# A change to a kernel

A Trainium2 kernel in raw Bass. Each change is traced through the code before it is run; then its result is given, and at the end why.

## The inputs

From the reference program:

~~~python
kernel_name = 'mk_decoder_preln_d2_seqx_r8_617a9c'
~~~

The reference program's inputs, by name, type and shape:

~~~text
x: float32 [8, 256, 128]
ctx_1024: float32 [8, 256, 128]
mask_SxS2_ik0: int32 [256, 256]
L0_attn_A_real: float32 [128]
L0_attn_A_imag: float32 [128]
L0_attn_B: float32 [128, 128]
L0_attn_C: float32 [128, 128]
L0_xattn_Wq: float32 [128, 128]
L0_xattn_bq: float32 [128]
L0_xattn_Wk: float32 [128, 128]
L0_xattn_bk: float32 [128]
L0_xattn_Wv: float32 [128, 128]
L0_xattn_bv: float32 [128]
L0_xattn_Wo: float32 [128, 128]
L0_xattn_bo: float32 [128]
L0_ffn_Wg: float32 [128, 128]
L0_ffn_bg: float32 [128]
L0_ffn_We: float32 [8, 128, 128]
L0_ffn_be: float32 [8, 128]
L1_attn_bv_q: float32 [128]
L1_attn_bv_k: float32 [128]
L1_attn_bv_v: float32 [128]
L1_xattn_Wq: float32 [128, 128]
L1_xattn_bq: float32 [128]
L1_xattn_Wk: float32 [128, 128]
L1_xattn_bk: float32 [128]
L1_xattn_Wv: float32 [128, 128]
L1_xattn_bv: float32 [128]
L1_xattn_Wo: float32 [128, 128]
L1_xattn_bo: float32 [128]
L1_ffn_Wg: float32 [8, 128]
L1_ffn_W1: float32 [8, 256, 128]
L1_ffn_W2: float32 [8, 128, 256]
L1_ffn_W3: float32 [8, 256, 128]
~~~

## The kernel

This version passes the check below. Parts that the changes do not touch are left out, as marked.

~~~python
from contextlib import ExitStack
import concourse.bass as bass
from concourse import mybir
ALU = mybir.AluOpType
ACT = mybir.ActivationFunctionType
AX = mybir.AxisListType
F32 = mybir.dt.float32
BF16 = mybir.dt.bfloat16
I32 = mybir.dt.int32
U32 = mybir.dt.uint32
P = 128
B, S, D = 8, 256, 128
NT = B * S // P
H, HD = 16, 8
E = 8
HID = 256
CAP = B * S // E
LANES = 4
ROUNDS = B // LANES
NLN = 6
SCALE = 1.0 / float(HD) ** 0.5
BIG = -1.0e30
DT = 0.01
SPLITS = 6
MROW = SPLITS * HD
KROWS = MROW + 3
NTILE = 16
NQUAD = 4
def decoder(nc, a, out):
    ctx = ExitStack()
    with ctx:
        def sb(name, shape, dt=F32):
            return ctx.enter_context(nc.sbuf_tensor(name, shape, dt))
        def sem(name):
            return ctx.enter_context(nc.semaphore(name))
        def lanes(name, shape, dt=F32):
            return [sb(f"{name}{p}", shape, dt) for p in range(LANES)]
        def bank(name):
            return ctx.enter_context(nc.psum_tensor(name, [P, 512], F32))
        score_ps = [bank(f"score_ps{i}") for i in range(2)]
        st_ps = [bank(f"st_ps{i}") for i in range(2)]
        lane_ps = [bank(f"lane_ps{i}") for i in range(2)]
        o_ps, t_ps = bank("o_ps"), bank("t_ps")
        quad_ps = [o_ps, t_ps]
        banks = score_ps + st_ps + lane_ps + [o_ps, t_ps]
        work_ps = lane_ps + quad_ps
        value_ps = st_ps + score_ps
        def turn_bank(i):
            return (lane_ps + score_ps)[i % 4]
        def out_ps(p):
            return lane_ps[p % 2] if p < LANES - 1 else score_ps[0]
        ident = sb("ident", [P, P])
        identb = sb("identb", [P, P], BF16)
        ones = sb("ones", [P, P])
        iota_rev = sb("iota_rev", [P, P])
        iota16 = sb("iota16", [P, 16])
        tokp = sb("tokp", [P, 2])
        tilec = sb("tilec", [P, NT])
        digits = sb("digits", [P, 3], I32)
        halfmask = sb("halfmask", [P, 384])
        selb = sb("selb", [E, E, P], BF16)
        blockb = sb("blockb", [P, P], BF16)
        below = sb("below", [P, P])
        emask = sb("emask", [P, E])
        wT = sb("wT", [P, 10, P])
        WQ, WK, WV, WO, SB, SC = 0, 2, 4, 6, 8, 9
        w_hash = sb("w_hash", [P, P])
        w_exp = sb("w_exp", [P, E, P])
        b_exp = sb("b_exp", [E, P])
        rows = sb("rows", [1, 5, P])
        cols = sb("cols", [P, 12])
        CQ, CK, CAR, CAI, CSQ, CSK = 0, 2, 4, 5, 6, 7
        sgn = sb("sgn", [P, 4])
        svb = sb("svb", [P, P])
        wg_pad = sb("wg_pad", [P, 248])
        w1n = sb("w1n", [P, 2 * E, P])
        w3n = sb("w3n", [P, 2 * E, P])
        w2n = sb("w2n", [P, E, HID])
        mask = sb("mask", [P, 2, S])
        mbar = sb("mbar", [P, 2, S])
        mbias = sb("mbias", [P, 2, S], BF16)
        blockf = sb("blockf", [P, P])
        er, ei = sb("er", [P, S]), sb("ei", [P, S])
        esin = ei
        t1, t2 = sb("t1", [P, S]), sb("t2", [P, S])
        rdec = sb("rdec", [P, S])
        sv = sb("sv", [P, 32])
        x_all = sb("x_all", [P, NT, D])
        z6 = sb("z6", [P, NT, D])
        nat = z6[:, 0:10, :]
        stat = lanes("stat", [P, 2, 6])
        mv = lanes("mv", [P, 2, 2])
        rstd = lanes("rstd", [P, 8])
        z = lanes("z", [P, 2, D])
        zT = lanes("zT", [P, S])
        probs_all = sb("probs_all", [P, 16, S])
        probs = [probs_all[:, 2 * i:2 * i + 2, :] for i in range(8)]
        zm = [probs_all[:, 0:E, :], probs_all[:, E:2 * E, :]]
        wa = [probs_all[:, 4 * p:4 * p + 2, :] for p in range(LANES)]
# ... lines 100 to 106 left out
        qst_all = sb("qst_all", [P, LANES * 8, S], BF16)
        qst = [qst_all[:, 8 * p:8 * p + 8, :] for p in range(LANES)]
        vx = [lanes(f"vx{l}_", [P, 2, H, 9]) for l in range(2)]
        mvx = lanes("mvx", [P, 2, H, 9])
# ... lines 111 to 113 left out
        mrest = lanes("mrest", [H, S])
        maski = probs[0].bitcast(I32)
        stmp = probs_all[:, 2, :]
        wg_nat = probs_all[0:E, 3, 0:P]
# ... lines 118 to 148 left out
        V, DB, F = uthr[:, 0:1], uthr[:, 1:2], uthr[:, 2:5]
# ... lines 150 to 169 left out
        def dram(name, shape, dt):
            return nc.dram_tensor(name, shape, dt, kind="Internal").ap()
# ... lines 172 to 188 left out
        k_stored = [sem(f"k_stored{p}") for p in range(LANES)]
        k_stacked = [sem(f"k_stacked{p}") for p in range(LANES)]
        ln_stats, ln_rstd, z_ready = sem("ln_stats"), sem("ln_rstd"), sem("z_ready")
        zT_psum, zT_ready = sem("zT_psum"), sem("zT_ready")
        w_psum, scan_done, h_ready = sem("w_psum"), sem("scan_done"), sem("h_ready")
        y_psum, resid = sem("y_psum"), sem("resid")
        q_psum, q_split = sem("q_psum"), sem("q_split")
        q_stored = [sem(f"q_stored{p}") for p in range(LANES)]
        q_stacked = [sem(f"q_stacked{p}") for p in range(LANES)]
        s_psum, s_maxed = sem("s_psum"), sem("s_maxed")
        mT_psum, m_split = sem("mT_psum"), sem("m_split")
        m_neg, emx_ready = sem("m_neg"), sem("emx_ready")
        m_stored = [sem(f"m_stored{p}") for p in range(LANES)]
        m_stacked = [sem(f"m_stacked{p}") for p in range(LANES)]
        st_psum, exp_done = sem("st_psum"), sem("exp_done")
        pv_done, o_evac = sem("pv_done"), sem("o_evac")
        t_psum, norm_done = sem("t_psum"), sem("norm_done")
        attT_psum, attT_ready = sem("attT_psum"), sem("attT_ready")
        lg_psum, lg_copied, lg_max, lg_exp = sem("lg_psum"), sem("lg_copied"), sem("lg_max"), sem("lg_exp")
        hot_ready, hotT_psum, hotT_ready = sem("hot_ready"), sem("hotT_psum"), sem("hotT_ready")
        bc_psum, zm_ready = sem("bc_psum"), sem("zm_ready")
        sign_ready, qb_ready, sg_psum = sem("sign_ready"), sem("qb_ready"), sem("sg_psum")
        tanh_done, aw_ready = sem("tanh_done"), sem("aw_ready")
        rows_out = sem("rows_out")
        zT6_psum, zT6_ready, gate_psum = sem("zT6_psum"), sem("zT6_ready"), sem("gate_psum")
        cmax_ready, cmaxT_psum, m8_ready, mbc_psum = sem("cmax_ready"), sem("cmaxT_psum"), sem("m8_ready"), sem("mbc_psum")
        nm_ready, gate_exp = sem("nm_ready"), sem("gate_exp")
        cnt_ready, tot_psum = sem("cnt_ready"), sem("tot_psum")
        ties_ready, ties_psum = sem("ties_ready"), sem("ties_psum")
        sel_ready, sel_psum = sem("sel_ready"), sem("sel_psum")
        pos_ready, pos_psum = sem("pos_ready"), sem("pos_psum")
# ... lines 220 to 229 left out
        def nth(r, p, n=1, k=None):
            return (LANES * r + p) * n + (n if k is None else k)
        def nth_ln(r, i, p):
            return r * NLN * LANES + i * LANES + p + 1
        def nth_zp(r, i, p):
            return r * (NLN - 1) * LANES + i * LANES + p + 1
        def y_no(r, i, p):
            return (r * 5 + i) * LANES + p + 1
        def tile_no(r, l, p, u):
            return ((r * 2 + l) * LANES + p) * NTILE + u
        def wait(eng, s, v):
            if isinstance(v, int) and v <= 0:
                return
            eng.wait_ge(s, v)
        AHEAD = ((0, 6), (6, 11), (11, 16), (16, 16))
        def head_at(h):
            return 64 * (h // 8), h % 8
        def xs(r, p):
            return x_all[:, bass.ds(2 * (LANES * r + p), 2), :] if not isinstance(r, int) else \
                x_all[:, 2 * (LANES * r + p):2 * (LANES * r + p) + 2, :]
        def z6s(r, p):
            t = 2 * (LANES * r + p)
            return z6[:, bass.ds(t, 2), :] if not isinstance(r, int) else z6[:, t:t + 2, :]
        def rounds(eng, body):
            body(0)
            for r in range(1, ROUNDS):
                body(r)
        turn = [([nat[:, i, :] for i in range(4 * j, 4 * j + 4)], wT[:, 4 * j:4 * j + 4, :]) for j in range(2)]
        turn.append(([nat[:, 8, :], nat[:, 9, :]], wT[:, 8:10, :]))
        NTURN = len(turn)
        turn_moe = []
        for src, dst in ((w1n, w1T), (w3n, w3T)):
            turn_moe += [([src[:, i, :] for i in range(4 * j, 4 * j + 4)], dst[:, 4 * j:4 * j + 4, :]) for j in range(4)]
        turn_moe += [([w2n[:, 2 * j + i // 2, P * (i % 2):P * (i % 2) + P] for i in range(4)],
                      w2T[:, 4 * j:4 * j + 4, :]) for j in range(4)]
        AHEAD_E = 3
        DIGITS = [(b, 2) for b in range(29, 0, -2)] + [(0, 1)]
        N_SMALL = 15 + 4 + 6 + 4
        @block.sync
        def _(sp):
            small = [
                (nat[:, WQ, :], a["L0_xattn_Wq"]), (nat[:, WQ + 1, :], a["L1_xattn_Wq"]),
                (nat[:, WK, :], a["L0_xattn_Wk"]), (nat[:, WK + 1, :], a["L1_xattn_Wk"]),
                (nat[:, WV, :], a["L0_xattn_Wv"]), (nat[:, WV + 1, :], a["L1_xattn_Wv"]),
                (nat[:, WO, :], a["L0_xattn_Wo"]), (nat[:, WO + 1, :], a["L1_xattn_Wo"]),
                (nat[:, SB, :], a["L0_attn_B"]), (nat[:, SC, :], a["L0_attn_C"]),
                (w_hash[:, :], a["L0_ffn_Wg"]), (w_exp[:, :, :], a["L0_ffn_We"].rearrange("e d f -> d e f")),
                (b_exp[:, :], a["L0_ffn_be"]), (wg_nat, a["L1_ffn_Wg"]),
                (maski, a["mask_SxS2_ik0"].rearrange("(t p) k -> p t k", p=P)),
            ]
            for i, n in enumerate(("L0_xattn_bq", "L1_xattn_bq", "L0_xattn_bk", "L1_xattn_bk")):
# ... lines 281 to 293 left out
            K_PARTS, Q_PARTS = ((0, 0, 0), (1, 1), (2,)), ((0, 1, 2), (0, 1), (0,))
            def store_parts(p, scr, plan, s):
                slot = 0
                for run in plan:
                    n = len(run)
                    src = parts[p][:, run[0]:run[0] + 1, :].to_broadcast([P, n, S]) if run[0] == run[-1] else \
                        parts[p][:, 0:n, :]
                    sp.dma_start(scr[slot:slot + n].rearrange("s p n -> p s n"), src).then_inc(s, 16)
                    slot += n
            def load_stack(dst, scr, s):
                rows_ = scr.rearrange("s (d e t) n -> e (s d) t n", d=HD, e=2)
                for e in range(2):
                    sp.dma_start(dst[64 * e:64 * e + MROW, :, :], rows_[e]).then_inc(s, 16)
            def stack_q(r, l, p):
                sp.wait_ge(q_stored[p], 16 * 3 * (2 * r + l + 1))
                load_stack(qst[p], qscr[p], q_stacked[p])
            def body(r):
                for p in range(LANES):
# ... lines 312 to 323 left out
                for l in range(2):
# ... lines 325 to 330 left out
                    for p in range(LANES):
# ... lines 332 to 334 left out
                        for e in range(2):
                            sp.dma_start(qst[p][64 * e + MROW:64 * e + KROWS, :, :],
                                         mscr[p][8 * e:8 * e + 8].rearrange("t j n -> j t n")).then_inc(m_stacked[p], 16)
            rounds(sp, body)
# ... lines 339 to 350 left out
        def _(pool):
            n = [0]
            def step(ins):
                n[0] += 1
                ins.then_inc(pool_step, 1)
                pool.wait_ge(pool_step, n[0])
# ... lines 357 to 361 left out
            pool.memset(wg_pad[:, :], 0.0)
            pool.tensor_copy(identb[:, :], ident[:, :]).then_inc(pool_const, 1)
            for p in range(LANES):
                for l in range(2):
# ... lines 366 to 403 left out
            def norm(r, i, p):
                pool.wait_ge(ln_stats, nth_ln(r, i, p))
                pool.tensor_scalar(rstd[p][:, 6:8], mv[p][:, :, 0], -1.0, None, ALU.mult)
                step(pool.tensor_scalar(rstd[p][:, 0:2], mv[p][:, :, 1], 1e-5, None, ALU.add))
                ins = pool.tensor_tensor(rstd[p][:, 2:4], rstd[p][:, 0:2], rstd[p][:, 4:6], ALU.pow)
                if i != 3:
                    step(ins)
                    ins = pool.tensor_tensor(rstd[p][:, 6:8], rstd[p][:, 6:8], rstd[p][:, 2:4], ALU.mult)
                ins.then_inc(ln_rstd, 1)
            def split(r, p):
                pool.wait_ge(k_raw, nth(r, p))
                if r > 0:
                    pool.wait_ge(q_stored[p], 16 * 3 * 2 * r)
                src = ytmp[p][:, :]
                step(pool.tensor_copy(parts[p][:, 0, :], src))
                step(pool.tensor_tensor(rest[p][:, :], src, parts[p][:, 0, :], ALU.subtract))
                step(pool.tensor_copy(parts[p][:, 1, :], rest[p][:, :]))
                pool.tensor_tensor(parts[p][:, 2, :], rest[p][:, :], parts[p][:, 1, :], ALU.subtract).then_inc(k_split[0], 1)
            def body(r):
                for i in range(NLN):
                    for p in range(LANES):
                        norm(r, i, p)
                    if i == 0:
                        for p in range(LANES):
                            split(r, p)
                    if i == 1 and r == 0:
                        constants()
            rounds(pool, body)
            def gather(e):
                for k in (2 * e, 2 * e + 1):
                    pool.indirect_dma_start(out=xg[:, k, :], out_offset=None, in_=zrows[:, :],
                                            in_offset=bass.IndirectOffsetOnAxis(ap=ids[:, k:k + 1], axis=0)
                                            ).then_inc(gathered[k], 16)
            def scatter(e):
                pool.wait_ge(y_ready, e + 1)
                if e > 0:
                    pool.wait_ge(scattered[0], 16 * e)
                    pool.wait_ge(scattered[1], 16 * e)
                for i in range(2):
                    k = 2 * e + i
                    pool.indirect_dma_start(out=out.rearrange("b s d -> (b s) d"),
                                            out_offset=bass.IndirectOffsetOnAxis(ap=ids[:, k:k + 1], axis=0),
                                            in_=ysc[e % 2][:, i, :], in_offset=None, compute_op=ALU.add,
                                            ).then_inc(scattered[i], 16)
# ... lines 448 to 456 left out
        def _(act):
            def copy(o, i):
                return act.activation(o, i, ACT.Copy)
# ... lines 460 to 472 left out
            def norm_apply(r, i, p):
                o = z6s(r, p) if i == NLN - 1 else z[p]
                act.wait_ge(ln_rstd, nth_ln(r, i, p))
                for t in range(2):
                    ins = act.activation(o[:, t, :], xs(r, p)[:, t, :], ACT.Identity, bias=rstd[p][:, 6 + t:7 + t],
                                         scale=rstd[p][:, 2 + t:3 + t])
                ins.then_inc(z_ready, 1)
            def zt(r, i, p):
                act.wait_ge(zT_psum, nth_zp(r, i, p))
                copy(zT[p][:, :], work_ps[p][:, 0:S]).then_inc(zT_ready, 1)
            def exps(r, l, p, v):
                n = tile_no(r, l, p, v)
                act.wait_ge(st_psum, n + 1)
                wait(act, pv_done, (n // 4 if isinstance(n, int) else quad_no(r, l, p, v // 4)) - 1)
                act.activation(probs[v % 8][:, :, :], st_ps[v % 2][:, :], ACT.Exp, scale=SCALE).then_inc(exp_done, 1)
            def quad_no(r, l, p, q):
                return ((r * 2 + l) * LANES + p) * NQUAD + q
            def evac(r, l, p, q):
                n = quad_no(r, l, p, q)
                act.wait_ge(pv_done, n + 1)
                wait(act, t_psum, n - 1)
                copy(oT[q % 2][:, :], quad_ps[q % 2][:, 0:S]).then_inc(o_evac, 1)
            def turned_out(r, l, p):
                act.wait_ge(attT_psum, r * 2 * LANES + l * LANES + p + 1)
                copy(attT[p], out_ps(p)[:, 0:S]).then_inc(attT_ready, 1)
            def body(r):
# ... lines 499 to 503 left out
                def vals(p, l):
                    act.wait_ge(v_psum, r * 2 * LANES + l * LANES + p + 1)
                    copy(vx[l][p][:, :, :, 0:HD],
                         value_ps[p][:, 0:S].rearrange("p (t h d) -> p t h d", h=H, d=HD)).then_inc(v_ready, 1)
# ... lines 508 to 520 left out
                for l in range(2):
# ... lines 522 to 548 left out
                    for p in range(LANES):
                        if l == 1:
                            act.wait_ge(m_neg, nth(r, p))
                            act.activation(emx[p][:, :, :], emx[p][:, :, :], ACT.Exp).then_inc(emx_ready, 1)
                        for q in range(NQUAD):
                            for i in range(4):
                                exps(r, l, p, 4 * q + i)
                            if q == 0 and p > 0:
                                turned_out(r, l, p - 1)
                            if q >= 1:
                                evac(r, l, p, q - 1)
                        if p == LANES - 1:
                            for pp in range(LANES - 1):
                                norm_apply(r, 2 + 3 * l, pp)
                        evac(r, l, p, NQUAD - 1)
                    turned_out(r, l, LANES - 1)
                    norm_apply(r, 2 + 3 * l, LANES - 1)
# ... lines 566 to 574 left out
            def turned_in(e):
                act.wait_ge(xgT_psum, e + 1)
                copy(xgT[:, 2 * e:2 * e + 2, :], lane_ps[e % 2][:, 0:S]).then_inc(xgT_ready, 1)
            def gated(e):
                act.wait_ge(up_psum, e + 1)
                if e >= 2:
                    act.wait_ge(hT_ready, e - 1)
                act.activation(act1[e % 2], score_ps[e % 2][:, :], ACT.Tanh, scale=0.5).then_inc(tanh1_done, 1)
                act.wait_ge(ws_added, e + 1)
                act.activation(wslot[:, 2 * e:2 * e + 2], wlog[:, 2 * e:2 * e + 2], ACT.Exp).then_inc(wslot_ready, 1)
# ... lines 585 to 590 left out
        def _(pe):
# ... lines 592 to 604 left out
            pe.wait_ge(dve_setup, 1)
            for kt in range(2):
                for qt in range(2):
                    ins = tr(t_ps[:, S * kt + P * qt:S * kt + P * qt + P], mask[:, qt, P * kt:P * kt + P], ident[:, :])
            ins.then_inc(setup_ps, 1)
            pe.wait_ge(setup_act, NTURN)
            pe.wait_ge(dve_setup, 2)
            def quad_no(r, l, p, q):
                return ((r * 2 + l) * LANES + p) * NQUAD + q
            def zt(r, i, p):
                pe.wait_ge(z_ready, nth_ln(r, i, p))
                for t in range(2):
                    ins = tr(work_ps[p][:, P * t:P * t + P], z[p][:, t, :], ident[:, :])
                ins.then_inc(zT_psum, 1)
            def score_tile(r, l, p, u):
                n = tile_no(r, l, p, u)
                if u == 0:
                    if l == 0 and p == 0:
                        pe.wait_ge(mv_ready, LANES * (r + 1))
                    pe.wait_ge(q_stacked[p], 16 * 2 * (2 * r + l + 1))
                    if l == 0:
                        pe.wait_ge(k_stacked[p], 16 * 4 * (r + 1))
                wait(pe, s_maxed, n - 1)
                qt, pair = u // 8, u % 8
                for i in range(2):
                    r0, t = head_at(2 * pair + i)
                    ins = mm(score_ps[u % 2][:, S * i:S * i + S], qst[p][r0:r0 + MROW, t, P * qt:P * qt + P],
                             kst[l][p][r0:r0 + MROW, t, :], start=True, stop=True)
                ins.then_inc(s_psum, 1)
            def st_tile(r, l, p, v):
                n = tile_no(r, l, p, v)
                if v == 0:
                    pe.wait_ge(m_stacked[p], 16 * 2 * (2 * r + l + 1))
                wait(pe, exp_done, n - 1)
                pair, kt = v // 2, v % 2
                if l == 1:
                    mm(st_ps[v % 2][:, :], identb[:, :], mbias[:, kt, :].unsqueeze(1).to_broadcast([P, 2, S]),
                       start=True, stop=False)
                for i in range(2):
                    r0, t = head_at(2 * pair + i)
                    ins = mm(st_ps[v % 2][:, S * i:S * i + S], kst[l][p][r0:r0 + KROWS, t, P * kt:P * kt + P],
                             qst[p][r0:r0 + KROWS, t, :], start=(l == 0), stop=(l == 0 or i == 1))
                ins.then_inc(st_psum, 1)
            def values(r, l, p, q):
                n = quad_no(r, l, p, q)
                pe.wait_ge(exp_done, 4 * n + 4)
                if p == 0 and q == 0:
                    pe.wait_ge(q_split, (2 * r + l) * LANES + LANES)
                wait(pe, norm_done, n - 1)
                for kt in range(2):
                    for j in range(4):
                        h = 4 * q + j
                        ins = mm(quad_ps[q % 2][32 * j:32 * j + 9, 0:S], vx[l][p][:, kt, h, :],
                                 probs[(4 * q + 2 * (j // 2) + kt) % 8][:, j % 2, :], start=(kt == 0), stop=(kt == 1),
                                 skip_group_check=True)
                ins.then_inc(pv_done, 1)
            def turn_out(r, l, p, q):
                n = quad_no(r, l, p, q)
                pe.wait_ge(o_evac, n + 1)
                for t in range(2):
                    ins = tr(quad_ps[q % 2][:, S + P * t:S + P * t + P], oT[q % 2][:, P * t:P * t + P], ident[:, :])
                ins.then_inc(t_psum, 1)
            def project(ps, lhs, w, brow, done):
                for t in range(2):
                    y = ps[:, S + P * t:S + P * t + P]
                    mm(y, ones[0:1, :], rows[0:1, brow, :], start=True, stop=False)
                    ins = mm(y, lhs[:, P * t:P * t + P], w, start=False, stop=True)
                ins.then_inc(done, 1)
            def body(r):
                for p in range(LANES):
                    wait(pe, z_ready, nth_ln(r - 1, NLN - 1, p) if not isinstance(r, int) or r > 0 else 0)
                    pe.wait_ge(ctx_ld[p], 16 * (r + 1))
                    for t in range(2):
                        ins = tr(work_ps[p][:, P * t:P * t + P], ctx_in[p][:, t, :], ident[:, :])
                    ins.then_inc(ctxT_psum, 1)
                def keys(p, l):
                    mm(work_ps[p][:, S:2 * S], wT[:, WK + l, :], ctxT[p], start=True, stop=True).then_inc(k_psum, 1)
                def vals(p, l):
                    for t in range(2):
                        v = value_ps[p][:, P * t:P * t + P]
                        mm(v, ones[0:1, :], rows[0:1, l, :], start=True, stop=False)
                        ins = mm(v, ctxT[p][:, P * t:P * t + P], wT[:, WV + l, :], start=False, stop=True)
                    ins.then_inc(v_psum, 1)
# ... lines 688 to 699 left out
                for p in range(LANES):
# ... lines 701 to 703 left out
                    for qt in range(2):
                        for kt in range(2):
                            ins = mm(value_ps[p][:, 144 * qt:144 * qt + 144].rearrange("p (h d) -> p h d", d=9),
                                     mbar[:, kt, P * qt:P * qt + P], vx[1][p][:, kt, :, 0:9], start=(kt == 0), stop=(kt == 1))
                    ins.then_inc(mv_psum, 1)
                for p in range(LANES):
# ... lines 710 to 730 left out
            def nth_zt(r, i, p):
                return r * (NLN - 2) * LANES + (i - (1 if i > 3 else 0)) * LANES + p + 1
            def maxima(r, l, p):
                pe.wait_ge(s_maxed, tile_no(r, l, p, NTILE - 1) + 1)
                for t in range(2):
                    ins = tr(lane_ps[p % 2][0:H, P * t:P * t + P], mx[p][:, t, :], ident[:, :])
                ins.then_inc(mT_psum, 1)
            def turn_attention(r, l, p):
                pe.wait_ge(norm_done, quad_no(r, l, p, NQUAD - 1) + 1)
                for t in range(2):
                    ins = tr(out_ps(p)[:, P * t:P * t + P], att[p][:, t, :], ident[:, :])
                ins.then_inc(attT_psum, 1)
            def project_attention(r, l, p):
                pe.wait_ge(attT_ready, r * 2 * LANES + l * LANES + p + 1)
                project(out_ps(p), attT[p], wT[:, WO + l, :], 2 + l, y_psum)
            def attend(r, l, p):
                for q in range(NQUAD):
                    u, end = AHEAD[q]
                    for i in range(4):
                        st_tile(r, l, p, 4 * q + i)
                        while p + 1 < LANES and u < end - (3 - i) * (end - AHEAD[q][0]) // 4:
                            score_tile(r, l, p + 1, u)
                            u += 1
# ... lines 754 to 793 left out
            def spread(r, p):
                pe.wait_ge(hotT_ready, nth(r, p))
                for e in range(E):
                    if p > 0 and e % 2 == 0:
                        pe.wait_ge(zm_ready, nth(r, p - 1, E // 2, e // 2 + 1))
                    ins = mm(banks[e // 2][:, S * (e % 2):S * (e % 2) + S], selb[:, e, :], hotTb[p],
                             start=True, stop=True)
                    if e % 2 == 1:
                        ins.then_inc(bc_psum, 1)
            def sign_attention(r):
                for p in range(LANES):
                    zt(r, 3, p)
                for p in range(LANES):
                    pe.wait_ge(qb_ready, nth(r, p))
                    mm(work_ps[p][:, 0:S], kb[p][:, 0:P], qb[p][:, :], start=True, stop=True)
                    mm(work_ps[p][:, S:S + P], kb[p][:, P:S], qb[p][:, P:S], start=True, stop=True).then_inc(sg_psum, 1)
                for p in range(LANES):
                    pe.wait_ge(aw_ready, nth(r, p))
                    mm(work_ps[p][:, S:S + P], aw[p][:, 0:P], z[p][:, 0, :], start=True, stop=True)
                    mm(work_ps[p][:, S + P:2 * S], aw[p][:, P:S], z[p][:, 0, :], start=True, stop=False)
                    mm(work_ps[p][:, S + P:2 * S], aw[p][:, S:384], z[p][:, 1, :], start=False, stop=True).then_inc(y_psum, 1)
# ... lines 815 to 825 left out
            pe.wait_ge(cmax_ready, 1)
            tr(t_ps[0:1, 0:P], g[:, 0:1], ident[:, :]).then_inc(cmaxT_psum, 1)
            pe.wait_ge(m8_ready, 1)
            mm(t_ps[:, 128:129], m8[0:1, P:2 * P], ones[0:1, 0:1], start=True, stop=True)
            mm(t_ps[:, 136:136 + E], ones[0:1, :], m8[0:1, P:P + E], start=True, stop=True).then_inc(mbc_psum, 1)
            pe.wait_ge(ld_moe, 48)
            for step_ in range(1 + len(DIGITS)):
# ... lines 833 to 841 left out
            pe.wait_ge(ties_ready, 1)
            mm(t_ps[:, 144:145], blockf[:, :], g[:, 20:21], start=True, stop=True)
            mm(t_ps[:, 148:149], below[:, :], cum[:, P - 1:P], start=True, stop=True).then_inc(ties_psum, 1)
            pe.wait_ge(sel_ready, 1)
            mm(t_ps[:, 152:153], below[:, :], cum[:, P - 1:P], start=True, stop=True)
            mm(t_ps[:, 160:160 + E], ones[:, :], g[:, 24:24 + E], start=True, stop=True).then_inc(sel_psum, 1)
            pe.wait_ge(pos_ready, 1)
            tr(t_ps[:, 256:384], pos[:, :], ident[:, :]).then_inc(pos_psum, 1)
            pe.wait_ge(hot_tiles, 1)
            for e in range(E):
                for c in range(NT):
                    n = E * c + e
                    ins = mm(st_ps[0][0:16, 32 * e:32 * e + 32].rearrange("p (v k) -> p v k", v=2), hot_high[:, n, :],
                             place[:, :, n, :], start=(c == 0), stop=(c == NT - 1))
            ins.then_inc(id_psum, 1)
            def down(e):
                pe.wait_ge(hT_ready, e + 1)
                if e >= 2:
                    pe.wait_ge(y_ready, e - 1)
                for i in range(2):
                    for t in range(2):
                        ins = mm(quad_ps[e % 2][:, P * i:P * i + P], hT[e % 2][:, t, P * i:P * i + P],
                                 w2T[:, 2 * e + t, :], start=(t == 0), stop=(t == 1))
                ins.then_inc(down_psum, 1)
            pe.wait_ge(moe_wT, len(turn_moe))
            def turn_in(e):
                for i in range(2):
                    pe.wait_ge(gathered[2 * e + i], 16)
                if e >= 2:
                    pe.wait_ge(ws_added, e - 1)
                for i in range(2):
                    ins = tr(lane_ps[e % 2][:, P * i:P * i + P], xg[:, 2 * e + i, :], ident[:, :])
                ins.then_inc(xgT_psum, 1)
            def score_again(e):
                pe.wait_ge(xgT_ready, e + 1)
                for i in range(2):
                    ins = mm(lane_ps[e % 2][:, S + i:S + i + 1], xgT[:, 2 * e + i, :], wg_pad[:, 120 + e:121 + e],
                             start=True, stop=True)
                ins.then_inc(ws_psum, 1)
            turn_in(0)
            for e in range(E):
# ... lines 883 to 887 left out
                for t in range(2):
                    mm(score_ps[e % 2][:, S * t:S * t + S], w1T[:, 2 * e + t, :], xgT[:, 2 * e:2 * e + 2, :],
                       start=True, stop=True)
                    ins = mm(st_ps[e % 2][:, S * t:S * t + S], w3T[:, 2 * e + t, :], xgT[:, 2 * e:2 * e + 2, :],
                             start=True, stop=True)
                ins.then_inc(up_psum, 1)
# ... lines 894 to 897 left out
        def _(dve):
            n = [0]
            def link(ins):
                n[0] += 1
                ins.then_inc(dve_chain, 1)
                dve.wait_ge(dve_chain, n[0])
# ... lines 904 to 917 left out
            link(tt(v[AR], v[T2_], v[INV], ALU.mult))
            link(stt(v[AI], v[NI], 2.0, v[INV], ALU.mult, ALU.mult))
            rdt = DT ** 0.5
            link(stt(v[CR], v[DR], rdt, v[INV], ALU.mult, ALU.mult))
            link(stt(v[CI], v[NI], rdt, v[INV], ALU.mult, ALU.mult))
            link(tt(v[T0], v[AI], v[AI], ALU.mult))
            link(stt(v[T1_], v[AR], v[AR], v[T0], ALU.mult, ALU.add))
            link(ts(v[Z0], v[T1_], 0.0, None, ALU.is_equal))
            tt(v[M2], v[T1_], v[Z0], ALU.add).then_inc(tab_sq, 1)
            dve.wait_ge(setup_ps, NTURN + 2)
            dve.wait_ge(pool_const, 2)
            dve.tensor_copy(wg_pad[:, 120:128], o_ps[:, 0:E])
            dve.tensor_copy(cols[:, 0:4], o_ps[:, E:E + 4])
            dve.tensor_copy(svb[:, :], o_ps[:, 256:384])
            ts(mbar[:, :, :], t_ps[:, :].rearrange("p (t q) -> p t q", t=2), -1.0, 1.0, ALU.mult, ALU.add)
            ts(mbias[:, :, :], t_ps[:, :].rearrange("p (t q) -> p t q", t=2), -1.0, -BIG, ALU.add, ALU.mult)
            dve.wait_ge(act_setup, 1)
            tt(sgn[:, 2:3], sgn[:, 0:1], sgn[:, 1:2], ALU.mult).then_inc(dve_setup, 1)
            dve.wait_ge(dve_setup, 2)
            def quad_no(r, l, p, q):
                return ((r * 2 + l) * LANES + p) * NQUAD + q
            def norm_stats(r, i, p):
                x = xs(r, p)
                wait(dve, z_ready, nth_ln(r, i, p) - LANES)
                dve.bn_stats(stat[p][:, 0, :], x[:, 0, :])
                link(dve.bn_stats(stat[p][:, 1, :], x[:, 1, :]))
                dve.bn_aggr(mv[p][:, 0, :], stat[p][:, 0, :])
                dve.bn_aggr(mv[p][:, 1, :], stat[p][:, 1, :]).then_inc(ln_stats, 1)
            def norm_apply(r, i, p):
                x = xs(r, p)
                dve.wait_ge(ln_rstd, nth_ln(r, i, p))
                for t in range(2):
                    ins = ts(z[p][:, t, :], x[:, t, :], mv[p][:, t, 0:1], rstd[p][:, 2 + t:3 + t], ALU.subtract, ALU.mult)
                ins.then_inc(z_ready, 1)
            def residual(r, i, p, ps):
                dve.wait_ge(y_psum, y_no(r, i, p))
                link(tt(xs(r, p), xs(r, p), ps[:, S:2 * S].rearrange("p (t d) -> p t d", t=2), ALU.add))
            def split(p, src, bias, done):
                link(ts(parts[p][:, 0, :], src, bias, None, ALU.add))
                link(stt(rest[p][:, :], src, bias, parts[p][:, 0, :], ALU.add, ALU.subtract))
                link(dve.tensor_copy(parts[p][:, 1, :], rest[p][:, :]))
                tt(parts[p][:, 2, :], rest[p][:, :], parts[p][:, 1, :], ALU.subtract).then_inc(done, 1)
            def maximum(r, l, p, u):
                k = tile_no(r, l, p, u)
                qt, pair = u // 8, u % 8
                dve.wait_ge(s_psum, k + 1)
                s2 = score_ps[u % 2][:, :].rearrange("p (i k) -> p i k", i=2)
                if l == 0:
                    dve.tensor_reduce(mx[p][:, qt, 2 * pair:2 * pair + 2], s2, AX.X, ALU.max).then_inc(s_maxed, 1)
                else:
                    for i in range(2):
                        h = 2 * pair + i
                        ins = dve.tensor_tensor_reduce(junk[p][u % 2][:, i, :], s2[:, i, :], mask[:, qt, :], 1.0, -3.0e38,
                                                       ALU.mult, ALU.max, mx[p][:, qt, h:h + 1])
                    ins.then_inc(s_maxed, 1)
            def split_max(r, l, p):
                if l == 1:
                    dve.wait_ge(s_maxed, tile_no(r, l, p, NTILE - 1) + 1)
                    ts(emx[p][:, :, :], mx[p][:, :, :], -SCALE, -1.0e-9, ALU.mult, ALU.min).then_inc(m_neg, 1)
                dve.wait_ge(mT_psum, r * 2 * LANES + l * LANES + p + 1)
                src = lane_ps[p % 2][0:H, 0:S]
                link(ts(mparts[p][:, 0, :], src, -1.0, None, ALU.mult))
                link(stt(mrest[p][:, :], src, -1.0, mparts[p][:, 0, :], ALU.mult, ALU.subtract))
                link(dve.tensor_copy(mparts[p][:, 1, :], mrest[p][:, :]))
                tt(mparts[p][:, 2, :], mrest[p][:, :], mparts[p][:, 1, :], ALU.subtract).then_inc(m_split, 1)
            def normalise(r, l, p, q):
                k = quad_no(r, l, p, q)
                dve.wait_ge(t_psum, k + 1)
                wait(dve, norm_done, k - 1)
                onum, orec = onums[q % 2], orecs[q % 2]
                t4 = quad_ps[q % 2][:, S:2 * S].rearrange("p (t j c) -> p t j c", t=2, j=4)
                num, den = t4[:, :, :, 0:HD], t4[:, :, :, HD]
                if l == 1:
                    dve.wait_ge(emx_ready, nth(r, p))
                    link(tt(onum[:, :, :, :], mvx[p][:, :, 4 * q:4 * q + 4, :],
                            emx[p][:, :, 4 * q:4 * q + 4].unsqueeze(3).to_broadcast([P, 2, 4, 9]), ALU.mult))
                    link(tt(onum[:, :, :, :], t4[:, :, :, 0:9], onum[:, :, :, :], ALU.add))
                    num, den = onum[:, :, :, 0:HD], onum[:, :, :, HD]
                link(dve.reciprocal(orec[:, :, :], den))
                tt(att[p][:, :, 32 * q:32 * q + 32].rearrange("p t (j d) -> p t j d", d=HD), num,
                   orec[:, :, :].unsqueeze(3).to_broadcast([P, 2, 4, HD]), ALU.mult).then_inc(norm_done, 1)
            def attention(r, l):
                for p in range(LANES):
# ... lines 1001 to 1005 left out
                    split(p, work_ps[p][:, S:2 * S], cols[:, CQ + l:CQ + l + 1], q_split)
                for u in range(NTILE):
                    maximum(r, l, 0, u)
                split_max(r, l, 0)
                for p in range(LANES - 1):
                    if p > 0:
                        normalise(r, l, p - 1, 2)
                        normalise(r, l, p - 1, 3)
                    for q in range(NQUAD):
                        if q == 2 and p > 0:
                            residual(r, 1 + 3 * l, p - 1, out_ps(p - 1))
                        for u in range(*AHEAD[q]):
                            maximum(r, l, p + 1, u)
                        if q == 2:
                            split_max(r, l, p + 1)
                        if q >= 2:
                            normalise(r, l, p, q - 2)
                last, ln = LANES - 1, 2 + 3 * l
                normalise(r, l, last - 1, 2)
                normalise(r, l, last - 1, 3)
                residual(r, 1 + 3 * l, last - 1, out_ps(last - 1))
                normalise(r, l, last, 0)
                norm_stats(r, ln, 0)
                norm_stats(r, ln, 1)
                normalise(r, l, last, 1)
                norm_stats(r, ln, 2)
                normalise(r, l, last, 2)
                normalise(r, l, last, 3)
                residual(r, 1 + 3 * l, last, out_ps(last))
                norm_stats(r, ln, last)
            def hashed_ffn(r):
                dve.wait_ge(pool_const, 5)
                for p in range(LANES):
                    lg = lexp[p]
                    dve.wait_ge(lg_copied, nth(r, p))
                    link(dve.tensor_reduce(lmax[p][:, 0:2], lg[:, :, :], AX.X, ALU.max))
                    ts(lmax[p][:, 2:4], lmax[p][:, 0:2], -1.0, None, ALU.mult).then_inc(lg_max, 1)
                    for t in range(2):
                        ins = stt(rest[p][:, P * t:P * t + P], lg[:, t, :], lmax[p][:, t:t + 1], iota_rev[:, :],
                                  ALU.is_ge, ALU.mult)
                    link(ins)
                    link(dve.tensor_reduce(stat[p][:, 0, 0:2], rest[p][:, :].rearrange("p (t d) -> p t d", t=2),
# ... lines 1048 to 1053 left out
                def select(p):
                    dve.wait_ge(lg_exp, nth(r, p))
                    dve.reciprocal(lmax[p][:, 6:8], lmax[p][:, 4:6])
                    for j in range(E // 2):
                        dve.wait_ge(bc_psum, nth(r, p, E // 2, j + 1))
                        if j == 0 and p >= 2:
                            dve.wait_ge(y_psum, y_no(r, 2, p - 2))
                        tt(zm[p % 2][:, 2 * j:2 * j + 2, :], zT[p][:, :].unsqueeze(1).to_broadcast([P, 2, S]),
                           banks[j][:, :].rearrange("p (i k) -> p i k", i=2), ALU.mult).then_inc(zm_ready, 1)
                def finish(p):
                    dve.wait_ge(y_psum, y_no(r, 2, p))
                    for t in range(2):
                        ins = ts(ytmp[p][:, P * t:P * t + P], work_ps[p][:, S + P * t:S + P * t + P], 0.0,
                                 lmax[p][:, 6 + t:7 + t], ALU.max, ALU.mult)
                    link(ins)
                    link(tt(xs(r, p), xs(r, p), ytmp[p][:, :].rearrange("p (t d) -> p t d", t=2), ALU.add))
                    norm_stats(r, 3, p)
# ... lines 1071 to 1075 left out
            def sign_attention(r):
# ... lines 1077 to 1084 left out
                for p in range(LANES):
                    dve.wait_ge(y_psum, y_no(r, 3, p))
                    link(tt(ytmp[p][:, :].rearrange("p (t d) -> p t d", t=2),
                            work_ps[p][:, S:2 * S].rearrange("p (t d) -> p t d", t=2),
                            svb[:, :].unsqueeze(1).to_broadcast([P, 2, P]), ALU.mult))
                    link(tt(xs(r, p), xs(r, p), ytmp[p][:, :].rearrange("p (t d) -> p t d", t=2), ALU.add))
                    norm_stats(r, 4, p)
# ... lines 1092 to 1157 left out
            dve.tensor_copy(nm8[:, :], t_ps[:, 136:136 + E])
            dve.tensor_copy(g[:, 2:3], t_ps[:, 128:129]).then_inc(nm_ready, 1)
            room = float(CAP) - 0.5
            ts(eq[:, :], sc[:, :], 0.0, None, ALU.is_ge, ALU.add, accum_out=cntb[:, 0:1]).then_inc(cnt_ready, 1)
# ... lines 1162 to 1206 left out
            tt(place[:, 1, :, :].rearrange("p (c e) k -> p c (e k)", e=E), hot_low.rearrange("p (c e) k -> p c (e k)", e=E),
               tilec[:, :].unsqueeze(2).to_broadcast([P, NT, E * 16]), ALU.mult).then_inc(hot_tiles, 1)
            dve.wait_ge(id_psum, 1)
            link(dve.tensor_copy(idpair[:, :], st_ps[0][0:16, 0:32 * E]))
            pair = idpair[:, :].rearrange("p (e v k) -> p e v k", v=2, k=16)
            stt(idrows[:, :, :], pair[:, :, 1, :], float(P), pair[:, :, 0, :], ALU.mult, ALU.add).then_inc(idrows_ready, 1)
            def weigh(e):
                dve.wait_ge(down_psum, e + 1)
                dve.wait_ge(wslot_ready, e + 1)
                if e >= 2:
                    dve.wait_ge(scattered[0], 16 * (e - 1))
                    dve.wait_ge(scattered[1], 16 * (e - 1))
                for i in range(2):
                    ins = ts(ysc[e % 2][:, i, :], quad_ps[e % 2][:, P * i:P * i + P],
                             wslot[:, 2 * e + i:2 * e + i + 1], rs8[:, e:e + 1], ALU.mult, ALU.mult)
                ins.then_inc(y_ready, 1)
# ... lines 1223 to 1235 left out
_INS = ["x", "ctx_1024", "mask_SxS2_ik0", "L0_attn_A_real", "L0_attn_A_imag", "L0_attn_B", "L0_attn_C",
# ... lines 1237 to 1240 left out
def kernel(**inputs):
# ... lines 1242 to 1247 left out
    for name in _INS:
        arr = _np.ascontiguousarray(inputs[name])
        arrays[f"in_{name}"] = arr
        aps[name] = nc.dram_tensor(f"in_{name}", arr.shape, _mybir.dt.from_np(arr.dtype), kind="ExternalInput").ap()
    out = nc.dram_tensor("out", (B, S, D), F32, kind="ExternalOutput").ap()
# ... lines 1253 to 1256 left out
~~~

## The check

Each version is built for the chip and then run in the instruction-level simulator with its race detector on. The run must end, and the outputs must be finite and agree with the reference within bounds. A version can fail by a data race, a semaphore race, a deadlock, NaN or inf, wrong values, a read of memory that it has not written, or a refusal by the build. The simulator fills memory that was never written with NaN and refuses most reads of bytes that still belong to an earlier tile.

## Change 1, to the kernel above

~~~diff
--- before.py
+++ after.py
@@ -20,6 +20,7 @@
 NLN = 6
 SCALE = 1.0 / float(HD) ** 0.5
 BIG = -1.0e30
+FMAX = 3.0e38
 DT = 0.01
 SPLITS = 6
 MROW = SPLITS * HD
@@ -47,6 +48,13 @@
         value_ps = st_ps + score_ps
         def turn_bank(i):
             return (lane_ps + score_ps)[i % 4]
+        def keep(eng, p, q, kt, r, done):
+            for j in range(2):
+                v = 4 * q + 2 * j + kt
+                eng.wait_ge(exp_done, tile_no(r, 1, p, v) + 1)
+                ins = eng.tensor_tensor(probs[v % 8], probs[v % 8], pmax[:, kt, :].unsqueeze(1).to_broadcast([P, 2, S]),
+                                        ALU.min)
+            ins.then_inc(done, 1)
         def out_ps(p):
             return lane_ps[p % 2] if p < LANES - 1 else score_ps[0]
         ident = sb("ident", [P, P])
@@ -78,7 +86,8 @@
         w2n = sb("w2n", [P, E, HID])
         mask = sb("mask", [P, 2, S])
         mbar = sb("mbar", [P, 2, S])
-        mbias = sb("mbias", [P, 2, S], BF16)
+        mbias = sb("mbias", [P, S], BF16)
+        pmax = sb("pmax", [P, 2, S], BF16)
         blockf = sb("blockf", [P, P])
         er, ei = sb("er", [P, S]), sb("ei", [P, S])
         esin = ei
@@ -201,6 +210,7 @@
         m_stored = [sem(f"m_stored{p}") for p in range(LANES)]
         m_stacked = [sem(f"m_stacked{p}") for p in range(LANES)]
         st_psum, exp_done = sem("st_psum"), sem("exp_done")
+        kept_dve = sem("kept_dve")
         pv_done, o_evac = sem("pv_done"), sem("o_evac")
         t_psum, norm_done = sem("t_psum"), sem("norm_done")
         attT_psum, attT_ready = sem("attT_psum"), sem("attT_ready")
@@ -262,7 +272,7 @@
             turn_moe += [([src[:, i, :] for i in range(4 * j, 4 * j + 4)], dst[:, 4 * j:4 * j + 4, :]) for j in range(4)]
         turn_moe += [([w2n[:, 2 * j + i // 2, P * (i % 2):P * (i % 2) + P] for i in range(4)],
                       w2T[:, 4 * j:4 * j + 4, :]) for j in range(4)]
-        AHEAD_E = 3
+        AHEAD_E = 4
         DIGITS = [(b, 2) for b in range(29, 0, -2)] + [(0, 1)]
         N_SMALL = 15 + 4 + 6 + 4
         @block.sync
@@ -637,17 +647,20 @@
                     pe.wait_ge(m_stacked[p], 16 * 2 * (2 * r + l + 1))
                 wait(pe, exp_done, n - 1)
                 pair, kt = v // 2, v % 2
-                if l == 1:
-                    mm(st_ps[v % 2][:, :], identb[:, :], mbias[:, kt, :].unsqueeze(1).to_broadcast([P, 2, S]),
+                biased = l == 1 and kt == 0
+                if biased:
+                    mm(st_ps[v % 2][:, :], identb[:, :], mbias[:, :].unsqueeze(1).to_broadcast([P, 2, S]),
                        start=True, stop=False)
                 for i in range(2):
                     r0, t = head_at(2 * pair + i)
                     ins = mm(st_ps[v % 2][:, S * i:S * i + S], kst[l][p][r0:r0 + KROWS, t, P * kt:P * kt + P],
-                             qst[p][r0:r0 + KROWS, t, :], start=(l == 0), stop=(l == 0 or i == 1))
+                             qst[p][r0:r0 + KROWS, t, :], start=not biased, stop=(not biased or i == 1))
                 ins.then_inc(st_psum, 1)
             def values(r, l, p, q):
                 n = quad_no(r, l, p, q)
                 pe.wait_ge(exp_done, 4 * n + 4)
+                if l == 1:
+                    pe.wait_ge(kept_dve, nth(r, p, NQUAD, q + 1))
                 if p == 0 and q == 0:
                     pe.wait_ge(q_split, (2 * r + l) * LANES + LANES)
                 wait(pe, norm_done, n - 1)
@@ -930,7 +943,8 @@
             dve.tensor_copy(cols[:, 0:4], o_ps[:, E:E + 4])
             dve.tensor_copy(svb[:, :], o_ps[:, 256:384])
             ts(mbar[:, :, :], t_ps[:, :].rearrange("p (t q) -> p t q", t=2), -1.0, 1.0, ALU.mult, ALU.add)
-            ts(mbias[:, :, :], t_ps[:, :].rearrange("p (t q) -> p t q", t=2), -1.0, -BIG, ALU.add, ALU.mult)
+            ts(mbias[:, :], t_ps[:, 0:S], -1.0, -BIG, ALU.add, ALU.mult)
+            ts(pmax[:, :, :], t_ps[:, :].rearrange("p (t q) -> p t q", t=2), FMAX, None, ALU.mult)
             dve.wait_ge(act_setup, 1)
             tt(sgn[:, 2:3], sgn[:, 0:1], sgn[:, 1:2], ALU.mult).then_inc(dve_setup, 1)
             dve.wait_ge(dve_setup, 2)
@@ -1018,17 +1032,27 @@
                             maximum(r, l, p + 1, u)
                         if q == 2:
                             split_max(r, l, p + 1)
+                        if l == 1:
+                            keep(dve, p, q, 1, r, kept_dve)
                         if q >= 2:
                             normalise(r, l, p, q - 2)
                 last, ln = LANES - 1, 2 + 3 * l
                 normalise(r, l, last - 1, 2)
                 normalise(r, l, last - 1, 3)
+                if l == 1:
+                    keep(dve, last, 0, 1, r, kept_dve)
                 residual(r, 1 + 3 * l, last - 1, out_ps(last - 1))
+                if l == 1:
+                    keep(dve, last, 1, 1, r, kept_dve)
                 normalise(r, l, last, 0)
                 norm_stats(r, ln, 0)
                 norm_stats(r, ln, 1)
+                if l == 1:
+                    keep(dve, last, 2, 1, r, kept_dve)
                 normalise(r, l, last, 1)
                 norm_stats(r, ln, 2)
+                if l == 1:
+                    keep(dve, last, 3, 1, r, kept_dve)
                 normalise(r, l, last, 2)
                 normalise(r, l, last, 3)
                 residual(r, 1 + 3 * l, last, out_ps(last))
~~~

### Trace

1. The hunks, in order.
- `FMAX = 3.0e38`: new constant.
- `keep`: waits `exp_done`, runs an in-place `ALU.min` of `probs[v % 8]` against `pmax[:, kt, :]` broadcast to [128, 2, 256], two tiles a call, one increment of `done`.
- `mbias` shrinks to [128, 256] BF16; `pmax` [128, 2, 256] BF16 is new.
- New semaphore `kept_dve`.
- `AHEAD_E` 3 to 4.
- `st_tile`: the bias matmul stays only for `l == 1, kt == 0`; `start` and `stop` follow `biased`; banks `st_ps[0]`, `st_ps[1]`.
- `values`: waits `kept_dve` for `l == 1`.
- DVE setup: `mbias` from `t_ps[:, 0:S]`, `pmax` from all of `t_ps`.
- DVE `attention`: four `keep` calls per lane, `kt = 1`, for `l == 1`.

2. Do the counts of `kept_dve` agree? DVE calls `keep` in order p = 0..3, q = 0..3: 16 increments a round. PE waits `nth(r, p, 4, q + 1) = (4r + p)*4 + q + 1`. For (0,0,0): 1. For (0,2,1): 10. For (1,3,3): 32, the total over two rounds. One engine increments, in queue order, on the second `min`; the counts match.

3. Are the indices right? `keep` touches v = 4q+1 and 4q+3, slots 1, 3 for even q and 5, 7 for odd q. `values` reads `probs[(4 * q + 2 * (j // 2) + kt) % 8]`, the same slots for `kt = 1`. `st_tile` sets `kt = v % 2`, so odd v is key tile 1. `t_ps[:, S*kt + P*qt ...]` holds the transposed mask, so `pmax[:, 1, :]` is [key, query] of key tile 1, the layout of `probs`. `t_ps[:, 0:S]` is key tile 0, which `mbias` needs.

4. Who writes `pmax` before its first read? The setup `ts`, after `dve.wait_ge(setup_ps, NTURN + 2)`. A later DVE `tt` increments `dve_setup` and `dve.wait_ge(dve_setup, 2)` follows, so the same-engine read is held by a semaphore. PE reads `mbias` after `pe.wait_ge(dve_setup, 2)`. BF16 keeps fp32's exponent range, to about 3.39e38, so 3.0e38 stays finite. `keep` has two SBUF inputs, both from partition 0, and `pmax` adds 512 bytes net per partition.

5. Races on `probs`. ACT write to DVE `min`: `exp_done >= tile_no + 1`; for (0,1,0), v = 1 is tile 65, wait 66. DVE write to PE read: `kept_dve`. The next ACT write of the slot, tile n+8 in quad N+2, waits `pv_done >= n // 4 - 1 = N + 1`, raised by `values` of quad N, which waited on `keep`. That orders ACT after DVE through PE. DVE's next `min` on the slot follows that ACT write. The two `min` of one call use different slots. No unordered pair is found.

6. PSUM flags. For `l == 1, kt == 1` both matmuls carry `start=True` into columns 0:256 and 256:512 of `st_ps[1]`. The Trainium skill, "PSUM — Partial Sum Buffer", states that such a matmul clears the bank's bits and not its data; each is a single matmul, so both halves hold. For `kt == 0` the bias matmul covers all 512 columns with `start=True` and the two others accumulate. The bank is reused behind `wait(pe, exp_done, n - 1)`, unchanged.

7. Deadlock? The lines of `attend` that call `values`, `turn_out`, `maxima` and `project_attention` are left out. What is printed: `keep(p, q)` needs `exps` up to 4q+3, which needs `st_tile` 4q+3 and `pv_done` of quad q−2, itself behind an earlier `keep`. Before `keep(p, q)` DVE runs `maximum` for `AHEAD[q]`, whose `score_tile` calls PE issues inside step q: for q = 0 the limit `end - (3 - i) * 6 // 4` gives 2, 3, 5, 6. `score_tile` u waits `s_maxed` of tile u−2; for step q+1 this needs DVE past `keep(q)`, which needs only step q's `st_tile`. On ACT, `evac(q - 1)` comes after the `exps` of quad q, and `keep(q - 1)` needs only `exps` of quad q−1. For lane 3, `keep(last, 0)` stands behind `normalise(2, 3)`, needing `evac(2, 3)`, which ACT issues before lane 3's `exps`. `keep(last, 1)` needs `exps` 4..7, behind `turned_out(2)` and `evac(3, 0)`; the first needs `normalise(2, 3)`, the second `keep(last, 0)`, both earlier on DVE. The printed lines form no cycle. Where `values(p, q)` sits relative to `maxima(p + 1)` is not printed: `keep(p, 2)` follows `split_max`, which waits `mT_psum`.

8. Values for unmasked and masked keys. Unmasked: `min(prob, 3e38) = prob`. Masked: `min(prob, 0) = 0` for any non-negative prob, as `exp(SCALE * -1e30)` gave before. The final arithmetic equals the old one provided the input of `min` is usable.

9. What does ACT write for a masked key of tile 1 now? `st_ps[1]` holds `q·k − m`, the rows `MROW:KROWS` carrying the negated maximum. For `l == 1`, `maximum` computes m as the max of `s2 * mask`, so m is the largest unmasked score, or 0 when a masked entry contributes its zero product. A masked score is not bounded by m. Before the change the bias `(mask − 1) * 1e30` drove it to −1e30; with `biased` false that term is gone. `act.activation(..., ACT.Exp, scale=SCALE)` overflows fp32 when `(s − m) * 0.3536 > 88.7`, that is `s − m > 251`. The result lands in `probs` as +inf before DVE clamps it.

10. Is a gap of 251 reachable? The drawn inputs are not printed. The code points to large scores: q and k are each split into three parts and combined over `SPLITS = 6` products, and m is split in three as well. Per round the exposure is 4 lanes × 16 heads × 256 queries × the masked share of 128 keys; one overflow suffices. With small weights the gap stays far below 251 and nothing happens. If inf appears, `min(inf, 0) = 0` removes it from the outputs; the Trainium skill, "ScalarE: Activation LUTs", describes saturation handling of out-of-range inputs, and does not say whether the simulator stops on an intermediate inf. The check's text demands finite outputs, and it lists NaN or inf as a failure. No NaN arises: `min` involves no inf × 0, and PE reads the slot only after the clamp.

11. `AHEAD_E`. Its uses are in left-out lines; `gather` has per-k buffers `xg[:, k, :]` and semaphores `gathered[k]`, so the printed lines show no slot shared by a deeper lookahead.

12. Weighing. No race, count error or illegal operand is shown. Two risks remain: an inf written by `Exp` into odd `probs` slots, dependent on unprinted input scale and on an intermediate check, and a cycle through the unprinted order in `attend`. Neither is established by a printed line, and the outputs stay finite and equal even under overflow. The riskiest new access is the in-place `min` on `probs`, closed by `eng.wait_ge(exp_done, tile_no(r, 1, p, v) + 1)` and `pe.wait_ge(kept_dve, ...)`. The forecast is a pass, with inf on the way as the likeliest failure.

Verdict before the run: it passes the check (chance of passing: 57 in 100).

### Result

The version produced NaN or inf.

~~~text
NonfiniteError: dt.float32@st_ps1_set:[[512, 128], [1, 512]]_acted has 1 nonfinite elements, 0.00152587890625%
~~~

## Trying a fix

Steps 9 and 10 found this fault. `st_ps1` is `st_ps[1]`, the odd tiles' bank; `_acted` points to the `Exp` result. One element of 128 × 512 is 0.0015 percent. ScalarE must cap the exponent at zero before `Exp`; `keep` acts too late.

~~~diff
--- before.py
+++ after.py
@@ -211,5 +211,5 @@
         m_stacked = [sem(f"m_stacked{p}") for p in range(LANES)]
         st_psum, exp_done = sem("st_psum"), sem("exp_done")
-        kept_dve = sem("kept_dve")
+        kept_dve, capped = sem("kept_dve"), sem("capped")
         pv_done, o_evac = sem("pv_done"), sem("o_evac")
         t_psum, norm_done = sem("t_psum"), sem("norm_done")
@@ -495,5 +495,10 @@
                 act.wait_ge(st_psum, n + 1)
                 wait(act, pv_done, (n // 4 if isinstance(n, int) else quad_no(r, l, p, v // 4)) - 1)
-                act.activation(probs[v % 8][:, :, :], st_ps[v % 2][:, :], ACT.Exp, scale=SCALE).then_inc(exp_done, 1)
+                if l == 1 and v % 2 == 1:
+                    act.activation(probs[v % 8][:, :, :], st_ps[v % 2][:, :], ACT.Relu, scale=-SCALE).then_inc(capped, 1)
+                    act.wait_ge(capped, nth(r, p, NTILE // 2, v // 2 + 1))
+                    act.activation(probs[v % 8][:, :, :], probs[v % 8][:, :, :], ACT.Exp, scale=-1.0).then_inc(exp_done, 1)
+                else:
+                    act.activation(probs[v % 8][:, :, :], st_ps[v % 2][:, :], ACT.Exp, scale=SCALE).then_inc(exp_done, 1)
             def quad_no(r, l, p, q):
                 return ((r * 2 + l) * LANES + p) * NQUAD + q
~~~

`Relu` of the negated score followed by `Exp` with scale -1 gives exp(min(x, 0)), at most about one. Unmasked scores keep their value up to rounding, and `keep` zeroes the masked ones. `capped` counts 8 per lane, 64 in all, and orders the in-place read. `exp_done` keeps its counts. The remaining risks are one more semaphore, and a cycle or race in the unprinted order that the inf hid. Chance of passing: 84 in 100.

The patched version passed the check.

The run confirms that capping the exponent before `Exp` clears the message; the patched version was not run on a chip. The patch cures the fault for the check and keeps `keep` and the dropped odd-tile bias matmul. It adds one more ScalarE pass and a `capped` wait per odd tile of `l == 1`. By the code `keep` already turns such an inf into zero before PE reads it, so the patch removes the intermediate inf that the check refuses and does not mend a wrong output. "ScalarE must cap the exponent" is too strong: the additive bias in `st_tile` is another place.

## Why change 1 failed

The deciding rule comes from the message: the simulator stops on a non-finite activation result, whatever follows. Before the change the `mbias` matmul added −1e30 to every masked key of `l == 1` ahead of the same `Exp` line; for `l == 0` the maximum covers all keys.

On a chip. Only the checker objects to this; by the code and the pages no harm to the result on a chip follows (not run).

The trace in hindsight. Step 9 found the cause. Steps 10 and 12 then discounted it. Step 10 argued that "`min(inf, 0) = 0` removes it from the outputs", and step 12 that "the outputs stay finite and equal even under overflow". Both left an intermediate check open and gave it too little weight, although the check lists "NaN or inf" as a failure without limiting it to outputs.

Step 10's "With small weights the gap stays far below 251" rests on a condition that no printed line gives. Its reading of the three-part splits as a sign of large scores was weak as well, since by the code such splits keep precision and do not show size. But 4 × 16 × 256 × 128 = 2,097,152 entries a round pass through the unbiased `Exp`, and the subtracted maximum does not bound the masked ones among them. The input scale is not printed, so overflow could not be ruled out and deserved more weight.

The counts in steps 2, 4, 5 and 7 recount correctly. One ordering in step 7 is false: ACT issues `evac(3, 0)` after `exps` 4..7 of lane 3, so `keep(last, 1)` does not stand behind it. The error only adds a dependency. The patched version keeps all the `keep` calls and the `kept_dve` waits and passed, so the cycle that step 12 feared through the unprinted order in `attend` did not occur.

To carry over. When a change moves an attention mask from an additive bias before `Exp` to a clamp after it, check whether the subtracted maximum still bounds the masked scores. If it does not, count any overflow that the inputs can reach as a failure of this check, since the simulator stops at the activation's result before the clamp runs.
